# A change to a kernel

A Trainium2 kernel in raw Bass. Each change is traced through the code before it is run; then its result is given, and at the end why.

## The inputs

From the reference program:

~~~python
kernel_name = 'mk_conv_seq_d1_conv_nhwc128_r4_9134ee'
~~~

The reference program's inputs, by name, type and shape:

~~~text
x: float32 [8, 16, 128, 32]
L0_conv_g1: float32 [32]
L0_conv_b1: float32 [32]
L0_conv_qkv_w: float32 [32, 96]
L0_conv_qkv_b: float32 [96]
L0_conv_rpb: float32 [441, 4]
L0_conv_proj_w: float32 [32, 32]
L0_conv_proj_b: float32 [32]
L0_conv_g2: float32 [32]
L0_conv_b2: float32 [32]
L0_conv_fc1_w: float32 [32, 128]
L0_conv_fc1_b: float32 [128]
L0_conv_fc2_w: float32 [128, 32]
L0_conv_fc2_b: float32 [32]
~~~

## The kernel

This version passes the check below. Parts that the changes do not touch are left out, as marked.

~~~python
from contextlib import ExitStack
import concourse.bass as bass
from concourse import mybir
B, H, W, C = 8, 16, 128, 32
HEADS, HD = 4, 8
WH, WW, SHIFT = 4, 32, 2
TOK = WH * WW
GW = W // WW
NG = H // WH
WPI = GW * NG
F = 4 * C
IMG = WPI * C
SCALE = HD ** -0.5
EPS = 1e-5
SLOT_PARTS = ((0, 0, 0, 1, 2, 1), (2, 1, 0, 0, 0, 1))
HIGH, MID, LOW = 0, 1, 2
AUX = 6
NBUF = 3
ROW = GW * 2 * NG * TOK
PAIRS = B * WPI // 2
PPI = WPI // 2
GROUPS = PAIRS // 2
OCTETS = PAIRS // 4
LEAD = 4
AV_LAG = 2
NPROB = 4
_WIDTHS = dict(g1=1, b1=1, qkb=1, qks=1, colscale=128, wqk=128, ident=128, id3=32,
# ... lines 28 to 32 left out
NPCOL = _at
PSPLIT = PCOL["g2"][0]
def swin_kernel(nc, x, params, rel_i_in, rel_j_in, aux_in, scratch, rel_scratch, out):
    fp32, bf16 = mybir.dt.float32, mybir.dt.bfloat16
    ALU, ACT, AX = mybir.AluOpType, mybir.ActivationFunctionType, mybir.AxisListType
    with ExitStack() as ctx:
        def sb(name, shape, dt=fp32):
            return ctx.enter_context(nc.sbuf_tensor(name, shape, dt))
        def sem(name):
            return ctx.enter_context(nc.semaphore(name))
        def two(name):
            return [sem(name + "0"), sem(name + "1")]
        X = sb("X", [128, B * IMG])
        par = sb("par", [128, NPCOL])
        def P(name):
            lo, hi = PCOL[name]
            return par[:, lo:hi]
# ... lines 50 to 80 left out
        yT2 = sb("yT2", [128, B, 512])
        va = sb("va", [128, 2, 16 + WPI * HEADS * 32])
        m_parts = sb("m_parts", [128, 2, 2, 32])
        m_rows = sb("m_rows", [32, 2, TOK], bf16)
        prob = sb("prob", [128, NPROB, 1024])
        oT = sb("oT", [128, 512])
        rec = sb("rec", [128, 32])
        onorm = sb("onorm", [128, 256])
        onT = sb("onT", [128, 256])
        m_tok = sb("m_tok", [128, 512])
        xT = sb("xT", [128, 512])
        res = sb("res", [128, 2, IMG])
        hT = [t[:, 2, :].bitcast(fp32) for t in (q_rows, k_rows)]
        def psum(name, cols):
            return ctx.enter_context(nc.psum_tensor(name, [128, cols], fp32))
        ps1, ps2, pq = psum("ps1", 1024), psum("ps2", 1024), psum("pq", 1024)
        pav, pch = psum("pav", 512), psum("pch", 512)
        Q0, Q1 = pq[:, 0:512], pq[:, 512:1024]
        FC1 = (ps1, pq, ps2)
        def first_home(j):
            return ps2 if j in (1, 3) else ps1
        def mlp_home(m, lo):
            return (pav, pch)[m % 2] if m < B - 1 else (Q1 if lo else Q0)
        d_x = [sem(f"d_x{b}") for b in range(B)]
        d_par, d_reli, d_relj = two("d_par"), sem("d_reli"), sem("d_relj")
        d_relraw, d_relscr = sem("d_relraw"), sem("d_relscr")
        d_aux = [sem(f"d_aux{i}") for i in range(NBUF)]
        d_scr = [sem("d_scr_hi"), sem("d_scr_mid"), sem("d_scr_lo")]
        d_first, d_aux_first = sem("d_first"), sem("d_aux_first")
        sel_zero, sel_ready, sel_done = sem("sel_zero"), sem("sel_ready"), sem("sel_done")
        q_first, k_first, k_last, lo_first = sem("q_first"), sem("k_first"), sem("k_last"), sem("lo_first")
        d_qk = [sem(f"d_qk{i}") for i in range(NBUF)]
        d_m = two("d_m")
# ... lines 114 to 123 left out
        yTp_done = two("yTp_done")
        yT_done, yT2_done, xpb_done, xmb_done = sem("yT_done"), sem("yT2_done"), sem("xpb_done"), sem("xmb_done")
        qk_done, hi_done, rest_done = sem("qk_done"), sem("hi_done"), sem("rest_done")
        mid_done, lo_done, vp_done, va_done = sem("mid_done"), sem("lo_done"), sem("vp_done"), sem("va_done")
        s1_done, max_done, mT_done = sem("s1_done"), sem("max_done"), sem("mT_done")
        mhi_done, mmid_done, mrow_done = sem("mhi_done"), sem("mmid_done"), sem("mrow_done")
        s2_done, exp_done, av_done = sem("s2_done"), sem("exp_done"), sem("av_done")
        oT_done, otok_done, rec_done, on_done = sem("oT_done"), sem("otok_done"), sem("rec_done"), sem("on_done")
        onTp_done, onT_done, proj_done, x2_done = (sem("onTp_done"), sem("onT_done"), sem("proj_done"),
                                                   sem("x2_done"))
# ... lines 134 to 137 left out
        def after(eng, s, count):
            if count > 0:
                eng.wait_ge(s, count)
        def first_norm(n):
            return (1, 0) if n == 1 else (0, max(n - 1, 0))
        def second_norm(m):
            return 1, m + 1
        def img(b):
            return X[:, b * IMG:(b + 1) * IMG]
        def per_window(t):
            return t.rearrange("p (n c) -> p n c", c=C)
        def slot(n, i):
            return i if n == 0 else 1 - i
        def low_parts(n, i):
            return 2 * n + i if n else 1
        def gather_first(eng, part, qk):
            eng.wait_ge(d_scr[part], 16)
            eng.wait_ge((zero_q, zero_k)[qk][0], 1)
            for s in range(6):
                if SLOT_PARTS[qk][s] == part:
                    dst = (q_rows, k_rows)[qk][s:128:8, 0, :].rearrange("p (a n) -> p a n", n=512)
                    src = scratch[0, part].rearrange("u a k e n -> k e (u a) n")[qk]
                    eng.dma_start(dst[:, 4:8], src[:, 4:8]).then_inc(d_first, 16)
        def window_rows(P_, hh, wi):
            at = ((P_ % PPI // 2 * 2 + hh) * NG + 2 * (P_ % 2) + wi) * TOK
            return slice(at, at + TOK)
        def gathered(n):
            return 16 * (13 * (n // NBUF) + (12 if n % NBUF else 0))
        def gather(eng, n, part, qk):
            eng.wait_ge(d_scr[part], 16 * (n + 1))
            if n >= NBUF:
                eng.wait_ge(s2_done, PPI * (n - NBUF + 1))
            else:
                eng.wait_ge((zero_q, zero_k)[qk][n], 1)
            for s in range(6):
                if SLOT_PARTS[qk][s] == part:
                    dst = (q_rows, k_rows)[qk][s:128:8, n % NBUF, :].rearrange("p (a n) -> p a n", n=512)
                    src = scratch[n % 2, part].rearrange("u a k e n -> k e (u a) n")[qk]
                    eng.dma_start(dst, src).then_inc(d_qk[n % NBUF], 16)
        FIRST = -LEAD
        def max_part(k, t):
            return m_parts[:, k % 2, 0].rearrange("p (e t i) -> p e t i", e=2, t=2)[:, :, t]
        def less_high(k):
            return m_parts[:, k % 2, 1].rearrange("p (e t i) -> p e t i", e=2, t=2)[:, :, 0]
        def max_halves(k):
            return m_parts[:, k % 2, 0].bitcast(bf16)[:, 1::2]
        def first_scores(p, place):
            if place == "end":
                return () if p in (5, 6) else range(p + LEAD + (p > 6), min(p + LEAD + 1 + (p > 6), PAIRS))
            return {(5, "scores"): (9,), (6, "bias"): (10,), (7, "values"): (11,)}.get((p, place), ())
        def first_maxima(p):
            return [j for place in ("values", "bias", "scores", "end") for j in first_scores(p, place)]
        def late_rows(p):
            return p in (2, 4)
        @block.sync
        def _(sp):
            sp.dma_start(img(0), x[:, 0:IMG]).then_inc(d_x[0], 16)
            sp.dma_start(img(1), x[:, IMG:2 * IMG]).then_inc(d_x[1], 16)
            sp.dma_start(par[:, PSPLIT:], params[:, PSPLIT:]).then_inc(d_par[1], 16)
            sp.dma_start(prob[:, 2, 0:512], rel_j_in).then_inc(d_relraw, 16)
            sp.dma_start(img(2), x[:, 2 * IMG:3 * IMG]).then_inc(d_x[2], 16)
            sp.dma_start(prob[:, 0, 0:512], rel_i_in).then_inc(d_reli, 16)
            sp.dma_start(aux_first[:].bitcast(fp32),
                         aux_in.rearrange("k j n -> (k j) n")[:, 0:ROW // 4].rearrange("r (a n) -> a r n", n=256)) \
                .then_inc(d_aux_first, 16)
            def aux_rows(i):
                lo = 0 if i else ROW // 2
                sp.wait_ge(zero_q[i], 1)
                sp.dma_start(q_rows[AUX:128:8, i, lo:].bitcast(fp32), aux_in[0, :, lo // 2:]).then_inc(d_aux[i], 16)
                sp.wait_ge(zero_k[i], 1)
                sp.dma_start(k_rows[AUX:128:8, i, lo:].bitcast(fp32), aux_in[1, :, lo // 2:]).then_inc(d_aux[i], 16)
# ... lines 209 to 214 left out
            def scatter(n, part):
                if n > 2:
                    sp.wait_ge(d_qk[(n - 2) % NBUF], gathered(n - 2))
                if n == 2:
                    sp.wait_ge(d_first, 192)
                sp.wait_ge((hi_done, mid_done, lo_done)[part], low_parts(n, 1) if part == LOW else 2 * n + 2)
                sp.dma_start(scratch[n % 2, part].rearrange("u a k e n -> (a k e) u n"),
                             parts[:, n % 2, part, :, :]).then_inc(d_scr[part], 16)
            def clear_max(n):
                sp.wait_ge(s2_done, PPI * (n - NBUF + 1))
                dst = q_rows[AUX:128:32, n % NBUF, :].bitcast(fp32)
                sp.dma_start(dst, aux_in[0, 0:1, :].to_broadcast([4, ROW // 2])).then_inc(d_qk[n % NBUF], 16)
            def send_max(k):
                b, wx = k // GW, k % GW
                sp.wait_ge(mrow_done, k + 1)
                sp.dma_start(q_rows[AUX:128:32, b % NBUF, wx * 1024:(wx + 1) * 1024],
                             m_rows[:, k % 2, :]).then_inc(d_m[k % 2], 16)
            def scatter_first(part):
                sp.wait_ge((hi_done, mid_done, lo_done)[part], low_parts(0, 1) if part == LOW else 2)
                sp.dma_start(scratch[0, part, 1].rearrange("a k e n -> (a k e) n"),
                             parts[:, 0, part, 1, :]).then_inc(d_scr[part], 16)
# ... lines 236 to 291 left out
        def _(pool):
# ... lines 293 to 295 left out
            def values_home(i):
                pool.memset(va[:, i], 0.0).then_inc(va_ready, 1)
                pool.wait_ge(va_ready, 2 * i + 1)
                pool.memset(va[:, i, 16:].rearrange("p (n c) -> p n c", c=32)[:, :, HD:HD + 1],
                            1.0).then_inc(va_ready, 1)
# ... lines 301 to 312 left out
            def mean_of(t):
                i, seq = t
                pool.wait_ge(sum_done[i], seq + 1)
                after(pool, xc_done[i], seq)
                pool.tensor_scalar(mean[:, i, :], ssum[:, i, :], 1.0 / C, None, ALU.mult).then_inc(mean_done[i], 1)
            def variance_of(t):
                i, seq = t
                pool.wait_ge(vsum_done[i], seq + 1)
                after(pool, rstd_done[i], seq)
                pool.tensor_scalar(var[:, i, :], vsum[:, i, :], 1.0 / C, EPS, ALU.mult, ALU.add).then_inc(var_done[i], 1)
            def center(t, n):
                i, seq = t
                pool.wait_ge(mean_done[i], seq + 1)
                after(pool, yn_done[i], seq)
                pool.tensor_tensor(per_window(xc[:, i, :]), per_window(img(n)),
                                   mean[:, i, :].unsqueeze(2).to_broadcast([128, WPI, C]),
                                   ALU.subtract).then_inc(xc_done[i], 1)
            def power(t):
                i, seq = t
                pool.wait_ge(var_done[i], seq + 1)
                after(pool, yn_done[i], seq)
                pool.tensor_tensor(rstd[:, i, :], var[:, i, :], neghalf[:], ALU.pow).then_inc(rstd_done[i], 1)
            def scale(t):
                i, seq = t
                pool.wait_ge(rstd_done[i], seq + 1)
                pool.wait_ge(xc_done[i], seq + 1)
                if i == 1 and seq:
                    after(pool, yT2_done, seq - 1)
                else:
                    after(pool, yTp_done[i], seq)
                pool.tensor_tensor(per_window(yn[:, i, :]), per_window(xc[:, i, :]),
                                   rstd[:, i, :].unsqueeze(2).to_broadcast([128, WPI, C]),
                                   ALU.mult).then_inc(yn_done[i], 1)
            def low_part(n, i):
                pool.wait_ge(mid_done, 2 * n + i + 1)
                after(pool, d_scr[LOW], 16 * (n - 1))
                u = slot(n, i)
                pool.tensor_tensor(parts[:, n % 2, LOW, u, :], rest[:, u, :], parts[:, n % 2, MID, u, :],
                                   ALU.subtract).then_inc(lo_done, 1)
            def square(t):
                i, seq = t
                pool.wait_ge(xc_done[i], seq + 1)
                pool.wait_ge(vsum_done[i], seq)
                pool.tensor_tensor(sq[:, i, :], xc[:, i, :], xc[:, i, :], ALU.mult).then_inc(sq_done[i], 1)
            def add_proj_bias(b):
                pool.wait_ge(pb_ready, 1)
                pool.wait_ge(xc_done[first_norm(b)[0]], first_norm(b)[1] + 1)
                pool.tensor_tensor(per_window(img(b)), per_window(img(b)),
                                   pb[:].unsqueeze(1).to_broadcast([128, WPI, C]), ALU.add).then_inc(xpb_done, 1)
            def add_mlp_bias(m):
                pool.wait_ge(xc_done[1], m + 2)
                pool.tensor_tensor(per_window(img(m)), per_window(img(m)),
                                   P("fc2b").unsqueeze(1).to_broadcast([128, WPI, C]), ALU.add).then_inc(xmb_done, 1)
            power(first_norm(0))
            power(first_norm(1))
# ... lines 368 to 411 left out
        def _(dve):
            dve.memset(zero[:], 0.0).then_inc(zero_ready, 1)
            dve.memset(k_rows[:, 0, ROW // 2:].bitcast(fp32), 0.0).then_inc(zero_k[0], 1)
            def sums(t, n):
                i, seq = t
                after(dve, xc_done[i], seq)
                dve.tensor_reduce(ssum[:, i, :], per_window(img(n)), AX.X, ALU.add).then_inc(sum_done[i], 1)
            def means(t, n):
                i, seq = t
                sums(t, n)
                dve.wait_ge(sum_done[i], seq + 1)
                dve.tensor_scalar(mean[:, i, :], ssum[:, i, :], 1.0 / C, None, ALU.mult).then_inc(mean_done[i], 1)
            def square_sums(t):
                i, seq = t
                dve.wait_ge(sq_done[i], seq + 1)
                after(dve, rstd_done[i], seq)
                dve.tensor_reduce(vsum[:, i, :], per_window(sq[:, i, :]), AX.X, ALU.add).then_inc(vsum_done[i], 1)
            def variances(t):
                i, seq = t
                square_sums(t)
                dve.wait_ge(vsum_done[i], seq + 1)
                dve.tensor_scalar(var[:, i, :], vsum[:, i, :], 1.0 / C, EPS, ALU.mult, ALU.add).then_inc(var_done[i], 1)
            def center(t, n):
                i, seq = t
                dve.wait_ge(mean_done[i], seq + 1)
                after(dve, yn_done[i], seq)
                dve.tensor_tensor(per_window(xc[:, i, :]), per_window(img(n)),
                                  mean[:, i, :].unsqueeze(2).to_broadcast([128, WPI, C]),
                                  ALU.subtract).then_inc(xc_done[i], 1)
            def scale(t):
                i, seq = t
                if i == 1 and seq:
                    after(dve, yT2_done, seq - 1)
                dve.wait_ge(rstd_done[i], seq + 1)
                dve.tensor_tensor(per_window(yn[:, i, :]), per_window(xc[:, i, :]),
                                  rstd[:, i, :].unsqueeze(2).to_broadcast([128, WPI, C]),
                                  ALU.mult).then_inc(yn_done[i], 1)
            def remainder(n, i, src):
                if n > 1:
                    dve.wait_ge(lo_done, low_parts(n - 1, i))
                elif n == 1:
                    dve.wait_ge((lo_done, lo_first)[i], 1)
                dve.wait_ge(hi_done, 2 * n + i + 1)
                u = slot(n, i)
                dve.scalar_tensor_tensor(rest[:, u, :], src, qk_bias[:], parts[:, n % 2, HIGH, u, :],
                                         ALU.add, ALU.subtract).then_inc(rest_done, 1)
            def row_max(j):
                k = j // 2
                dve.wait_ge(s1_done, j + 1)
                if j % 2 == 0:
                    after(dve, mT_done, k - 1)
                dst = max_part(k, 0).rearrange("p e (a g) -> p e a g", g=NG)[:, :, :, 2 * (j % 2):2 * (j % 2) + 2]
                dve.tensor_reduce(dst, first_home(j)[:].rearrange("p (a u n) -> p a u n", u=2, n=TOK), AX.X, ALU.max,
                                  negate=True).then_inc(max_done, 1)
            def split_max(k):
                dve.wait_ge(max_done, 2 * k + 2)
                high = max_halves(k).rearrange("p (e t i) -> p e t i", e=2, t=2)[:, :, 0].unsqueeze(3)
                dve.tensor_reduce(less_high(k), high, AX.X, ALU.max, negate=True).then_inc(mhi_done, 1)
                dve.wait_ge(mhi_done, k + 1)
                both = m_parts[:, k % 2].rearrange("p u (e t i) -> p e t i u", e=2, t=2)[:, :, 0]
                dve.tensor_reduce(max_part(k, 1), both, AX.X, ALU.add).then_inc(mmid_done, 1)
            def normalize(q):
                dve.wait_ge(otok_done, q + 1)
                o = pch[:].rearrange("p (n c) -> p n c", c=16)
                after(dve, on_done, q)
                dve.reciprocal(rec[:].unsqueeze(2), o[:, :, HD:HD + 1]).then_inc(rec_done, 1)
                dve.wait_ge(rec_done, q + 1)
                dve.tensor_tensor(onorm[:].rearrange("p (n d) -> p n d", d=HD), o[:, :, 0:HD],
                                  rec[:].unsqueeze(2).to_broadcast([128, 32, HD]), ALU.mult).then_inc(on_done, 1)
            def add_attention(q):
                dve.wait_ge(proj_done, q + 1)
                dve.wait_ge(xpb_done, q // 2 + 1)
                xs = img(q // 2).rearrange("p (g t c) -> p t g c", g=NG, t=GW)[:, 2 * (q % 2):2 * (q % 2) + 2]
                dve.tensor_tensor(xs, xs, pch[:, 0:256].rearrange("p (t g c) -> p t g c", t=2, g=NG),
                                  ALU.add).then_inc(x2_done, 1)
            def mlp_tokens(m, lo=0, hi=512):
                dve.wait_ge(fc2_done, m + 1 + lo // 256)
                after(dve, res_done, m)
                dve.transpose(m_tok[:, lo:hi], mlp_home(m, lo)[:, lo:hi]).then_inc(mtok_done, 1)
            def add_residual(m, lo=0, hi=512):
                dve.wait_ge(mtok_done, m + 1 + lo // 256)
                dve.wait_ge(xmb_done, m + 1)
                after(dve, d_out[m % 2], 16 * (m // 2))
                dve.tensor_tensor(res[:, m % 2, lo:hi], m_tok[:, lo:hi], img(m)[:, lo:hi], ALU.add).then_inc(res_done, 1)
            def channels_second(m):
                i, seq = second_norm(m)
                dve.wait_ge(yn_done[i], seq + 1)
                dve.transpose(yT2[:, m, :], yn[:, i, :]).then_inc(yT2_done, 1)
            def square(t):
                i, seq = t
                dve.wait_ge(xc_done[i], seq + 1)
                after(dve, vsum_done[i], seq)
                dve.tensor_tensor(sq[:, i, :], xc[:, i, :], xc[:, i, :], ALU.mult).then_inc(sq_done[i], 1)
# ... lines 505 to 516 left out
            dve.scalar_tensor_tensor(qk_bias[:], P("qkb"), P("qks"), ps1[:, 0:1], ALU.mult,
                                     ALU.add).then_inc(b_ready, 1)
            variances(first_norm(1))
            scale(first_norm(0))
# ... lines 521 to 534 left out
            dve.wait_ge(b_ps, 2)
            dve.tensor_scalar(v_bias[:], Q0[:, 0:128], P("vb"), None, ALU.add).then_inc(b_ready, 1)
            dve.wait_ge(mid_done, 1)
            dve.wait_ge(rest_done, 1)
            dve.tensor_tensor(parts[:, 0, LOW, 0, :], rest[:, 0, :], parts[:, 0, MID, 0, :], ALU.subtract) \
                .then_inc(lo_first, 1)
            dve.tensor_tensor(f_bias[:], Q0[:, 128:129], P("fc1b"), ALU.add).then_inc(b_ready, 1)
            dve.wait_ge(pb_ps, 1)
            dve.tensor_tensor(pb[:], Q0[:, 256:256 + C], P("pb"), ALU.add).then_inc(pb_ready, 1)
            dve.wait_ge(sel_done, 1)
            dve.tensor_copy(k_rows[:, 0, 0:1024], ps2[:]).then_inc(k_first, 1)
            dve.wait_ge(sel_done, 2)
            dve.tensor_copy(k_rows[:, 0, 1024:1536], pch[:]).then_inc(k_first, 1)
            row_max(0)
            row_max(1)
# ... lines 550 to 556 left out
            def copy_oT(q):
                dve.wait_ge(av_done, 4 * q + 4)
                dve.wait_ge(otok_done, q)
                dve.tensor_copy(oT[:], pav[:]).then_inc(oT_done, 1)
            def copy_onT(q):
                dve.wait_ge(onTp_done, q + 1)
                dve.wait_ge(proj_done, q)
                dve.tensor_copy(onT[:], pch[:, 0:256]).then_inc(onT_done, 1)
            for p in range(PAIRS):
                b, s = p // PPI, p % PPI
# ... lines 567 to 578 left out
                if s == 4 and 0 <= b - 1 < B - 2:
                    dve.wait_ge(x2_done, 2 * b)
                    sums(second_norm(b - 1), b - 1)
                if s == 5 and 3 <= b + 3 < B:
# ... lines 583 to 591 left out
                if s == 4 and b == B - 1:
                    dve.wait_ge(x2_done, 2 * b)
                    means(second_norm(b - 1), b - 1)
                    center(second_norm(b - 1), b - 1)
# ... lines 596 to 603 left out
            add_attention(OCTETS - 1)
            dve.wait_ge(x2_done, OCTETS)
            means(second_norm(B - 1), B - 1)
            center(second_norm(B - 1), B - 1)
# ... lines 608 to 625 left out
        def _(act):
            def square(t):
                i, seq = t
                act.wait_ge(xc_done[i], seq + 1)
                after(act, vsum_done[i], seq)
                act.activation(sq[:, i, :], xc[:, i, :], ACT.Square).then_inc(sq_done[i], 1)
            def copy_yT(n, src):
                i, seq = first_norm(n)
                act.wait_ge(yTp_done[i], seq + 1)
                after(act, vp_done, n - 1)
                act.activation(yT[:, n % 2, :], src, ACT.Copy).then_inc(yT_done, 1)
            def high_part(n, i, src):
                act.wait_ge(qk_done, n + 1)
                after(act, d_scr[HIGH], 16 * (n - 1))
                act.activation(parts[:, n % 2, HIGH, slot(n, i), :], src, ACT.Identity,
                               bias=qk_bias[:]).then_inc(hi_done, 1)
            def middle_part(n, i):
                act.wait_ge(rest_done, 2 * n + i + 1)
                after(act, d_scr[MID], 16 * (n - 1))
                act.activation(parts[:, n % 2, MID, slot(n, i), :], rest[:, slot(n, i), :], ACT.Copy).then_inc(mid_done, 1)
            def values(n):
                act.wait_ge(vp_done, n + 1)
                after(act, av_done, PPI * (n - 1))
                dst = va[:, n % 2, 16:].rearrange("p (u i c) -> p u i c", u=2, c=32)[:, :, :, 0:HD]
                src = pq[:].rearrange("p (u x) -> p u x", u=2)[:, :, 0:256].rearrange("p u (i c) -> p u i c", c=HD)
                act.activation(dst, src, ACT.Copy).then_inc(va_done, 1)
            def max_rows(k):
                act.wait_ge(mT_done, k + 1)
                after(act, d_m[k % 2], 16 * (k // 2))
                act.activation(m_rows[:, k % 2, :], Q1[0:32, 0:TOK], ACT.Copy).then_inc(mrow_done, 1)
            def exponential(j):
                act.wait_ge(s2_done, j + 1)
                after(act, av_done, j - NPROB + 1)
                act.activation(prob[:, j % NPROB, :], ps2[:], ACT.Exp).then_inc(exp_done, 1)
            def gelu(m, half):
                act.wait_ge(fc1_done, 2 * m + half + 1)
                after(act, fc2_done, m - 1)
                act.activation(hT[m % 2][:, 1024 * half:1024 * (half + 1)], FC1[(2 * m + half) % 3][:], ACT.Gelu,
                               bias=f_bias[:]).then_inc(gelu_done, 1)
# ... lines 665 to 677 left out
            act.activation(rel_parts[:, HIGH, :], rel_raw, ACT.Copy).then_inc(relj_hi, 1)
            copy_yT(0, Q0)
            act.wait_ge(relj_rest, 1)
            act.activation(rel_parts[:, MID, :], rel_rest, ACT.Copy).then_inc(relj_mid, 1)
# ... lines 682 to 684 left out
            act.wait_ge(b_ready, 1)
            high_part(0, 0, pch[:])
            high_part(0, 1, pav[:])
            middle_part(0, 0)
            copy_yT(1, Q1)
            middle_part(0, 1)
            act.wait_ge(sel_done, 1)
            act.activation(q_rows[:, 0, 0:1024], ps1[:], ACT.Copy).then_inc(q_first, 1)
            act.wait_ge(sel_done, 2)
            act.activation(k_rows[:, 0, 1536:2048], pav[:], ACT.Copy).then_inc(k_last, 1)
            act.activation(q_rows[:, 0, 1024:2048], pq[:], ACT.Copy).then_inc(q_first, 1)
            square(first_norm(2))
            gather_first(act, MID, 0)
            gather_first(act, MID, 1)
            for p in range(FIRST, PAIRS):
                b, s = p // PPI, p % PPI
                n = b + 2
                if p >= 0 and n < B:
                    if s == 0:
                        copy_yT(n, Q0)
                    if s == 1:
                        high_part(n, 0, Q1)
                    if s == 2:
                        high_part(n, 1, Q0)
                if p % 4 == 3 and 0 <= (p - 7) // 4 < OCTETS:
                    q = (p - 7) // 4
                    act.wait_ge(onTp_done, q + 1)
                    after(act, proj_done, q)
                    act.activation(onT[:], pch[:, 0:256], ACT.Copy).then_inc(onT_done, 1)
                if s == 5 and 1 <= b + 1 < B:
                    if b == 0:
                        act.wait_ge(va_ready, 4)
                    values(b + 1)
                if p % 4 == 1 and 0 <= (p - 5) // 4 < OCTETS:
                    q = (p - 5) // 4
                    act.wait_ge(av_done, 4 * q + 4)
                    after(act, otok_done, q)
                    act.activation(oT[:], pav[:], ACT.Copy).then_inc(oT_done, 1)
                if p % 2 == 0 and 0 <= (p + 2) // 2 < GROUPS and not late_rows(p):
                    max_rows((p + 2) // 2)
                if 0 <= p < PAIRS:
# ... lines 726 to 732 left out
                if p == -1:
                    act.wait_ge(va_ready, 2)
                    values(0)
                    high_part(1, 0, pav[:])
                    high_part(1, 1, pch[:])
                    middle_part(1, 0)
                    middle_part(1, 1)
# ... lines 740 to 747 left out
            act.wait_ge(fc1_done, 2 * B)
            for lo in (0, 256):
                dst = hT[(B - 1) % 2][:, 1024:2048].rearrange("p (w n) -> p w n", n=512)[:, :, lo:lo + 256]
                src = FC1[(2 * B - 1) % 3][:].rearrange("p (w n) -> p w n", n=512)[:, :, lo:lo + 256]
                act.activation(dst, src, ACT.Gelu, bias=f_bias[:]).then_inc(gelu_done, 1)
        @block.tensor
        def _(pe):
            def transpose_first(n, dst):
                i, seq = first_norm(n)
                pe.wait_ge(yn_done[i], seq + 1)
                for g in range(NG):
                    mm = pe.transpose(dst[:, 128 * g:128 * (g + 1)], yn[:, i, 128 * g:128 * (g + 1)], P("ident"))
                mm.then_inc(yTp_done[i], 1)
            def project_qk(n, banks):
                pe.wait_ge(yT_done, n + 1)
                for c in range(2):
                    for u in range(2):
                        rows, cols = slice(64 * u, 64 * (u + 1)), slice(64 * c, 64 * (c + 1))
                        mm = pe.matmul(banks[u][cols, :], wqk[rows, cols], yT[rows, n % 2, :], start=True, stop=True)
                mm.then_inc(qk_done, 1)
            def project_v(n):
                pe.wait_ge(mrow_done, max(PPI * n // 2, 1))
                for g in range(NG):
                    for c in range(2):
                        at = 128 * g + 64 * c
                        for u in range(2):
                            rows = slice(64 * u, 64 * (u + 1))
                            mm = pe.matmul((Q0, Q1)[u][64 * c:64 * (c + 1), 64 * g:64 * (g + 1)],
                                           yT[rows, n % 2, at:at + 64], wv[rows, rows], start=True, stop=True)
                mm.then_inc(vp_done, 1)
            def transpose_max(k):
                pe.wait_ge(mmid_done, k + 1)
                if k:
                    pe.wait_ge(mrow_done, k)
                    pe.wait_ge(va_done, min((2 * k + 1) // PPI + 1, B))
                if k % 4 == 2 and 2 <= (k + 2) // 4 + 1 < B:
                    pe.wait_ge(rest_done, 2 * ((k + 2) // 4 + 1) + 1)
                else:
                    pe.wait_ge(yT_done, 2)
                pe.matmul(Q1[0:32, 0:TOK], max_halves(k), ident_b[:], start=True, stop=True).then_inc(mT_done, 1)
            def bias_s1(j):
                home = first_home(j)
                if j < 2:
                    pe.wait_ge(q_first, 1)
                    pe.wait_ge(k_first, 1)
                elif j < LEAD:
                    after(pe, max_done, j - 1)
                else:
                    pe.wait_ge(max_done, j)
                for c in range(2):
                    for e in range(2):
                        pe.matmul(home[64 * c:64 * (c + 1), 512 * e:512 * (e + 1)],
                                  ident_b[64 * e:64 * (e + 1), 64 * e:64 * (e + 1)],
                                  rel_i[64 * e:64 * (e + 1), c].unsqueeze(2).to_broadcast([64, 2, 2, TOK]),
                                  start=True, stop=False)
            def scores_s1(j):
                b, home = j // PPI, first_home(j)
                if j == 2:
                    pe.wait_ge(q_first, 2)
                    pe.wait_ge(k_first, 2)
                    pe.wait_ge(k_last, 1)
                if j == 4:
                    pe.wait_ge(d_first, 192)
                if j == (0 if b else 4) + PPI * b and b < NBUF:
                    pe.wait_ge(d_aux[b], 32)
                if j % PPI == 0 and b:
                    pe.wait_ge(d_qk[b % NBUF], gathered(b))
                for hh in range(2):
                    for wi in range(2):
                        rows = window_rows(j, hh, wi)
                        at = 256 * hh + 128 * wi
                        for c in range(2):
                            half = slice(rows.start + 64 * c, rows.start + 64 * (c + 1))
                            for e in range(2):
                                mm = pe.matmul(home[64 * c:64 * (c + 1), 512 * e + at:512 * e + at + TOK],
                                               q_rows[64 * e:64 * e + 64, b % NBUF, half],
                                               k_rows[64 * e:64 * e + 64, b % NBUF, rows],
                                               start=False, stop=hh == 1 and wi == 1)
                mm.then_inc(s1_done, 1)
            def bias_s2(j):
                if j == 0:
                    pe.wait_ge(max_done, LEAD)
                    pe.wait_ge(d_relj, 16)
                    pe.wait_ge(ident_ready, 2)
                after(pe, exp_done, j)
                for e in range(2):
                    for c in range(GW):
                        pe.matmul(ps2[32 * c:32 * (c + 1), 512 * e:512 * (e + 1)], id3_b[0:96, :],
                                  rel_j[0:96, c, e].unsqueeze(2).to_broadcast([96, 2, 2, TOK]),
                                  start=True, stop=False)
            def scores_s2(j):
# ... lines 839 to 841 left out
                for hh in range(2):
                    for wi in range(2):
                        rows = window_rows(j, hh, wi)
                        at = 256 * hh + 128 * wi
                        for c in range(2):
                            half = slice(rows.start + 64 * c, rows.start + 64 * (c + 1))
                            for e in range(2):
                                mm = pe.matmul(ps2[64 * c:64 * (c + 1), 512 * e + at:512 * e + at + TOK],
                                               k_rows[64 * e:64 * e + 64, b % NBUF, half],
                                               q_rows[64 * e:64 * e + 64, b % NBUF, rows],
                                               start=False, stop=hh == 1 and wi == 1)
                mm.then_inc(s2_done, 1)
            def weighted_values(j):
                b = j // PPI
                if j % PPI == 0:
                    pe.wait_ge(va_done, b + 1)
                if j % 4 == 0:
                    after(pe, oT_done, j // 4)
                if j == 0:
                    pe.wait_ge(rest_done, 4)
                pe.wait_ge(exp_done, j + 1)
                for wi in range(2):
                    g, wx = 2 * (j % 2) + wi, j % PPI // 2
                    for h in range(HEADS):
                        at = 16 * (1 - wi) + (((wx // 2 * NG + g) * 2 + wx % 2) * HEADS + h) * 32
                        src = (h % 2) * 512 + (h // 2) * 256 + wi * 128
                        mm = pe.matmul(pav[32 * h:32 * (h + 1), 128 * (j % 4):128 * (j % 4 + 1)],
                                       va[:, b % 2, at:at + 32], prob[:, j % NPROB, src:src + 128],
                                       start=wi == 0, stop=wi == 1)
                mm.then_inc(av_done, 1)
            def fc1(m):
                pe.wait_ge(yT2_done, m + 1)
                if m == 0:
                    pe.wait_ge(max_done, PAIRS)
                    pe.wait_ge(mrow_done, GROUPS)
                    pe.wait_ge(va_done, B)
                else:
                    pe.wait_ge(gelu_done, 2 * m - 1)
                if m == 1:
                    pe.wait_ge(exp_done, PAIRS)
                for wx in range(GW):
                    bank = FC1[(2 * m + wx // 2) % 3][:, 512 * (wx % 2):512 * (wx % 2 + 1)]
                    mm = pe.matmul(bank, w1[32 * wx:32 * (wx + 1), :], yT2[32 * wx:32 * (wx + 1), m, :], start=True,
                                   stop=True)
                    if wx % 2 == 1:
                        mm.then_inc(fc1_done, 1)
            def fc2_last():
                pe.wait_ge(xT_done, 1)
                for lo in (0, 256):
                    pe.matmul(mlp_home(B - 1, lo)[:, lo:lo + 256], P("ident"), xT[:, lo:lo + 256], start=True, stop=False)
                for half in range(2):
                    lo, hi = 256 * half, 256 * (half + 1)
                    pe.wait_ge(gelu_done, 2 * B + half)
                    for wx in range(GW):
                        mm = pe.matmul(mlp_home(B - 1, lo)[32 * wx:32 * (wx + 1), lo:hi], P("w2"),
                                       hT[(B - 1) % 2][:, 512 * wx + lo:512 * wx + hi], start=False, stop=True)
                    mm.then_inc(fc2_done, 1)
            def fc2(m):
                pe.wait_ge(gelu_done, 2 * m + (2 if m < B - 1 else 0))
                if m == 0:
                    pe.wait_ge(oT_done, OCTETS)
                elif m == 1:
                    pe.wait_ge(x2_done, OCTETS)
                elif m < B - 1:
                    pe.wait_ge(mtok_done, m - 1)
# ... lines 907 to 909 left out
                for lo, hi in parts_of:
                    for wx in range(GW):
                        mm = pe.matmul(mlp_home(m, lo)[32 * wx:32 * (wx + 1), lo:hi], P("w2"),
                                       hT[m % 2][:, 512 * wx + lo:512 * wx + hi], start=True, stop=True)
                    mm.then_inc(fc2_done, 1)
            pe.wait_ge(w_ready, 1)
            mm = pe.matmul(ps1[:, 0:1], wqk_c[0:64, :], P("b1")[0:64, :], start=True, stop=True)
            mm.then_inc(b_ps, 1)
            def keep_busy(count, home):
                for _ in range(count):
                    pe.matmul(home, P("ident"), P("ident"), start=True, stop=True)
            def select_rows(blocks, homes, spare=0):
                for part in (3, HIGH, MID, LOW):
                    if spare and part == LOW:
                        pe.wait_ge(yT_done, 2)
                        keep_busy(spare, Q1[:, 0:128])
                    if part < 3:
                        pe.wait_ge((hi_done, mid_done, lo_first)[part], 1)
                    for qk in range(2):
                        for i, a in enumerate(blocks):
                            rows = slice(32 * a, 32 * a + 32)
                            src = aux_first[rows, :] if part == 3 else parts[rows, 0, part, 0, :]
                            mm = pe.matmul(homes[qk][i], sel[rows, qk, part, :], src, start=part == 3, stop=part == LOW)
                mm.then_inc(sel_done, 1)
            keep_busy(10, ps2[:, 0:128])
            transpose_first(0, Q0)
            keep_busy(2, Q1[:, 0:128])
            pe.wait_ge(w_ready, 2)
            project_qk(0, (pch[:], pav[:]))
            pe.wait_ge(w_ready, 4)
            pe.wait_ge(b_ready, 1)
            pe.wait_ge(yT_done, 1)
            pe.matmul(Q0[:, 0:128], P("wv"), b1wide[:], start=True, stop=True)
            pe.matmul(Q0[:, 128:129], P("w1")[0:32, :], P("b2")[0:32, :], start=True, stop=True).then_inc(b_ps, 1)
            transpose_first(1, Q1)
            pe.wait_ge(sel_ready, 8)
            pe.wait_ge(d_aux_first, 16)
            select_rows((0, 1), ((ps1[:, 0:512], ps1[:, 512:1024]), (ps2[:, 0:512], ps2[:, 512:1024])), spare=1)
            pe.wait_ge(b_ready, 3)
            pe.matmul(Q0[:, 256:256 + C], v_bias[:], P("wpb"), start=True, stop=True).then_inc(pb_ps, 1)
            keep_busy(2, Q1[:, 0:128])
            pe.wait_ge(pb_ready, 1)
            pe.wait_ge(yT_done, 2)
            pe.wait_ge(hi_done, 2)
            pe.wait_ge(rest_done, 2)
            select_rows((2, 3), ((Q0, Q1), (pch[:], pav[:])))
            pe.wait_ge(reli_ready, 1)
            pe.wait_ge(ident_ready, 1)
            def tokens_first(q):
                pe.wait_ge(oT_done, q + 1)
                after(pe, x2_done, q)
                for u in range(4):
                    mm = pe.transpose(pch[:, 128 * u:128 * (u + 1)], oT[:, 128 * u:128 * (u + 1)], P("ident"))
                mm.then_inc(otok_done, 1)
            def channels_first(q):
                pe.wait_ge(on_done, q + 1)
                for t in range(2):
                    mm = pe.transpose(pch[:, 128 * t:128 * (t + 1)], onorm[:, 128 * t:128 * (t + 1)], P("ident"))
                mm.then_inc(onTp_done, 1)
            def project_out(q):
                pe.wait_ge(onT_done, q + 1)
                for t in range(2):
                    mm = pe.matmul(pch[:, 128 * t:128 * (t + 1)], onT[:, 128 * t:128 * (t + 1)], P("wp"),
                                   start=True, stop=True)
                mm.then_inc(proj_done, 1)
            for p in range(FIRST, PAIRS):
                b, s = p // PPI, p % PPI
                n = b + 2
                def first_ahead(place):
                    for j in first_scores(p, place) if p >= 0 else ():
                        bias_s1(j)
                        scores_s1(j)
                if p % 4 == 3 and 0 <= (p - 7) // 4 < OCTETS:
                    channels_first((p - 7) // 4)
                if p % 4 == 0 and 0 <= (p - 8) // 4 < OCTETS:
                    project_out((p - 8) // 4)
                if p >= 0 and n < B:
                    if s == 0 and b:
                        pe.wait_ge(va_done, n - 1)
                        transpose_first(n, Q0)
                    if s == 1:
                        pe.wait_ge(mrow_done, (p - 1 + 2) // 2 + 1)
                        project_qk(n, (Q0, Q1))
                if p % 4 == 2 and 0 <= (p - 6) // 4 < OCTETS:
                    tokens_first((p - 6) // 4)
                if s == 5 and 1 <= b + 1 < B:
                    if n < B:
                        pe.wait_ge(rest_done, 2 * n + 2)
                    project_v(b + 1)
                if p > 6 and p % 2 == 0 and (p + 2) // 2 < GROUPS:
                    transpose_max((p + 2) // 2)
                first_ahead("values")
                if p < 0:
                    bias_s1(p + LEAD)
                    scores_s1(p + LEAD)
                if p == -3:
                    pe.wait_ge(q_first, 2)
                    keep_busy(3, Q0[:, 0:128])
                if p == -1:
                    project_v(0)
                if 0 <= p - AV_LAG < PAIRS:
                    weighted_values(p - AV_LAG)
                first_ahead("bias")
                if 0 <= p < PAIRS:
                    bias_s2(p)
                if p in (-2, 0, 6):
                    transpose_max((p + 2) // 2)
                if p == -2:
                    pe.wait_ge(k_first, 2)
                    pe.wait_ge(k_last, 1)
                    project_qk(1, (pch[:], pav[:]))
                first_ahead("scores")
                if 0 <= p < PAIRS:
                    scores_s2(p)
                if p == 0:
                    pe.wait_ge(va_done, n - 1)
                    transpose_first(n, Q0)
                first_ahead("end")
                if late_rows(p):
                    transpose_max((p + 2) // 2)
                if p == PAIRS - 2:
                    fc1(0)
            project_out(OCTETS - 2)
            weighted_values(PAIRS - 2)
            weighted_values(PAIRS - 1)
            tokens_first(OCTETS - 1)
            fc1(1)
            channels_first(OCTETS - 1)
            fc2(0)
            project_out(OCTETS - 1)
            fc1(2)
            fc2(1)
# ... lines 1042 to 1045 left out
def _to_tokens(x):
    import numpy as np
    x = np.roll(x, (-SHIFT, -SHIFT), axis=(1, 2))
    x = x.reshape(B, NG, WH, GW, WW, C).transpose(2, 4, 0, 1, 3, 5)
    return np.ascontiguousarray(x.reshape(TOK, B * IMG))
def _from_tokens(y):
    import numpy as np
    y = y.reshape(WH, WW, B, NG, GW, C).transpose(2, 3, 0, 4, 1, 5).reshape(B, H, W, C)
    return np.ascontiguousarray(np.roll(y, (SHIFT, SHIFT), axis=(1, 2)))
def _pack(p):
    import numpy as np
    a = np.zeros((128, NPCOL), np.float32)
    def put(name, v):
        lo, hi = PCOL[name]
        a[:, lo:hi] = v
    def part(name):
        lo, hi = PCOL[name]
        return a[:, lo:hi]
    for n, k in (("g1", "g1"), ("b1", "b1"), ("g2", "g2"), ("b2", "b2")):
        put(n, np.tile(p[k], GW)[:, None])
    put("fc1b", p["fc1_b"][:, None])
    scale = np.tile(np.repeat([SCALE, 1.0], 16), 4).astype(np.float32)
    put("qks", scale[:, None])
    put("colscale", scale[None, :])
    put("vb", np.tile(p["qkv_b"][2 * C:], GW)[:, None])
# ... lines 1071 to 1073 left out
    put("w1", np.tile(p["fc1_w"], (GW, 1)))
    put("w2", p["fc2_w"])
    put("id3", np.tile(np.eye(32, dtype=np.float32), (4, 1)))
    wqk, wv, wp, qkb = part("wqk"), part("wv"), part("wp"), part("qkb")
# ... lines 1078 to 1088 left out
    for gp in range(2):
# ... lines 1090 to 1094 left out
def _rel(rpb):
    import numpy as np
    t = rpb.T.reshape(2, 2, 2 * WH - 1, 2 * WW - 1)
    y, xx = np.divmod(np.arange(TOK), WW)
    dy, dx = y[:, None] - y[None, :] + WH - 1, xx[:, None] - xx[None, :] + WW - 1
    full = t[:, :, dy, dx]
    by_i = full.transpose(1, 2, 0, 3).reshape(2, 2, 64, 2, TOK).transpose(0, 2, 1, 3, 4)
    by_j = full.transpose(3, 1, 0, 2)
    return [np.ascontiguousarray(by_i.reshape(TOK, 512)), np.ascontiguousarray(by_j.reshape(TOK, 512))]
# ... lines 1104 to 1118 left out
    both = np.stack([q, k]).reshape(2, 16, ROW)
# ... lines 1120 to 1122 left out
def kernel(**inputs):
# ... lines 1124 to 1130 left out
    ins = [nc.dram_tensor(k, v.shape, mybir.dt.float32, kind="ExternalInput").ap() for k, v in arrays.items()]
    scratch = nc.dram_tensor("slots", (2, 3, 2, 4, 2, 16, 512), mybir.dt.bfloat16, kind="Internal").ap()
    out = nc.dram_tensor("y_tok", (TOK, B * IMG), mybir.dt.float32, kind="ExternalOutput").ap()
    rel_scratch = nc.dram_tensor("bias_parts", (3, 32, GW, 512), mybir.dt.bfloat16, kind="Internal").ap()
# ... lines 1135 to 1138 left out
~~~

## The check

Each version is built for the chip and then run in the instruction-level simulator with its race detector on. The run must end, and the outputs must be finite and agree with the reference within bounds. A version can fail by a data race, a semaphore race, a deadlock, NaN or inf, wrong values, a read of memory that it has not written, or a refusal by the build. The simulator fills memory that was never written with NaN and refuses most reads of bytes that still belong to an earlier tile.

## Change 1, to the kernel above

~~~diff
--- before.py
+++ after.py
@@ -93,9 +93,11 @@
         hT = [t[:, 2, :].bitcast(fp32) for t in (q_rows, k_rows)]
         def psum(name, cols):
             return ctx.enter_context(nc.psum_tensor(name, [128, cols], fp32))
-        ps1, ps2, pq = psum("ps1", 1024), psum("ps2", 1024), psum("pq", 1024)
-        pav, pch = psum("pav", 512), psum("pch", 512)
-        Q0, Q1 = pq[:, 0:512], pq[:, 512:1024]
+        ps1, ps2, pqc = psum("ps1", 1024), psum("ps2", 1024), psum("pq", 1536)
+        pav = psum("pav", 512)
+        pq, pch = pqc[:, 0:1024], pqc[:, 1024:1536]
+        po = pqc[:, 512:1536].rearrange("p (g x) -> p g x", g=NG)[:, :, 0:2 * C]
+        Q1, Q0 = pq[:, 0:512], pq[:, 512:1024]
         FC1 = (ps1, pq, ps2)
         def first_home(j):
             return ps2 if j in (1, 3) else ps1
@@ -187,6 +189,8 @@
             return {(5, "scores"): (9,), (6, "bias"): (10,), (7, "values"): (11,)}.get((p, place), ())
         def first_maxima(p):
             return [j for place in ("values", "bias", "scores", "end") for j in first_scores(p, place)]
+        def rows_behind_bias(p):
+            return p in (-2, 0, 6) or p > 0 and p % PPI == 0 and p // PPI + 2 < B
         def late_rows(p):
             return p in (2, 4)
         @block.sync
@@ -482,8 +486,10 @@
                 dve.wait_ge(proj_done, q + 1)
                 dve.wait_ge(xpb_done, q // 2 + 1)
                 xs = img(q // 2).rearrange("p (g t c) -> p t g c", g=NG, t=GW)[:, 2 * (q % 2):2 * (q % 2) + 2]
-                dve.tensor_tensor(xs, xs, pch[:, 0:256].rearrange("p (t g c) -> p t g c", t=2, g=NG),
-                                  ALU.add).then_inc(x2_done, 1)
+                src = po.rearrange("p g (t c) -> p t g c", c=C)
+                if q >= OCTETS - 2:
+                    src = pch[:, 0:256].rearrange("p (t g c) -> p t g c", t=2, g=NG)
+                dve.tensor_tensor(xs, xs, src, ALU.add).then_inc(x2_done, 1)
             def mlp_tokens(m, lo=0, hi=512):
                 dve.wait_ge(fc2_done, m + 1 + lo // 256)
                 after(dve, res_done, m)
@@ -701,7 +707,7 @@
                 n = b + 2
                 if p >= 0 and n < B:
                     if s == 0:
-                        copy_yT(n, Q0)
+                        copy_yT(n, Q1 if b else Q0)
                     if s == 1:
                         high_part(n, 0, Q1)
                     if s == 2:
@@ -760,19 +766,21 @@
                 mm.then_inc(yTp_done[i], 1)
             def project_qk(n, banks):
                 pe.wait_ge(yT_done, n + 1)
+                after(pe, x2_done, 2 * n - 5)
                 for c in range(2):
                     for u in range(2):
                         rows, cols = slice(64 * u, 64 * (u + 1)), slice(64 * c, 64 * (c + 1))
                         mm = pe.matmul(banks[u][cols, :], wqk[rows, cols], yT[rows, n % 2, :], start=True, stop=True)
                 mm.then_inc(qk_done, 1)
             def project_v(n):
+                after(pe, x2_done, 2 * n - 2)
                 pe.wait_ge(mrow_done, max(PPI * n // 2, 1))
                 for g in range(NG):
                     for c in range(2):
                         at = 128 * g + 64 * c
                         for u in range(2):
                             rows = slice(64 * u, 64 * (u + 1))
-                            mm = pe.matmul((Q0, Q1)[u][64 * c:64 * (c + 1), 64 * g:64 * (g + 1)],
+                            mm = pe.matmul((Q1, Q0)[u][64 * c:64 * (c + 1), 64 * g:64 * (g + 1)],
                                            yT[rows, n % 2, at:at + 64], wv[rows, rows], start=True, stop=True)
                 mm.then_inc(vp_done, 1)
             def transpose_max(k):
@@ -782,6 +790,8 @@
                     pe.wait_ge(va_done, min((2 * k + 1) // PPI + 1, B))
                 if k % 4 == 2 and 2 <= (k + 2) // 4 + 1 < B:
                     pe.wait_ge(rest_done, 2 * ((k + 2) // 4 + 1) + 1)
+                elif k % 4 == 1 and 2 < (k + 3) // 4 + 1 < B:
+                    pe.wait_ge(yT_done, (k + 3) // 4 + 2)
                 else:
                     pe.wait_ge(yT_done, 2)
                 pe.matmul(Q1[0:32, 0:TOK], max_halves(k), ident_b[:], start=True, stop=True).then_inc(mT_done, 1)
@@ -875,6 +885,7 @@
                     pe.wait_ge(max_done, PAIRS)
                     pe.wait_ge(mrow_done, GROUPS)
                     pe.wait_ge(va_done, B)
+                    pe.wait_ge(x2_done, OCTETS - 2)
                 else:
                     pe.wait_ge(gelu_done, 2 * m - 1)
                 if m == 1:
@@ -952,7 +963,7 @@
             pe.wait_ge(yT_done, 2)
             pe.wait_ge(hi_done, 2)
             pe.wait_ge(rest_done, 2)
-            select_rows((2, 3), ((Q0, Q1), (pch[:], pav[:])))
+            select_rows((2, 3), ((Q1, Q0), (pch[:], pav[:])))
             pe.wait_ge(reli_ready, 1)
             pe.wait_ge(ident_ready, 1)
             def tokens_first(q):
@@ -968,9 +979,24 @@
                 mm.then_inc(onTp_done, 1)
             def project_out(q):
                 pe.wait_ge(onT_done, q + 1)
+                if q >= OCTETS - 2:
+                    for t in range(2):
+                        mm = pe.matmul(pch[:, 128 * t:128 * (t + 1)], onT[:, 128 * t:128 * (t + 1)], P("wp"),
+                                       start=True, stop=True)
+                    mm.then_inc(proj_done, 1)
+                    return
+                b = q // 2 + 1
+                if q % 2 == 0:
+                    pe.wait_ge(va_done, min(b + 1, B))
+                elif b + 2 < B:
+                    pe.wait_ge(rest_done, 2 * (b + 2) + 2)
                 for t in range(2):
-                    mm = pe.matmul(pch[:, 128 * t:128 * (t + 1)], onT[:, 128 * t:128 * (t + 1)], P("wp"),
-                                   start=True, stop=True)
+                    for c in range(2):
+                        at = 128 * t + 64 * c
+                        for gp in range(2):
+                            rows = slice(64 * gp, 64 * (gp + 1))
+                            mm = pe.matmul(po[64 * c:64 * (c + 1), 2 * gp:2 * gp + 2, C * t:C * (t + 1)],
+                                           onT[rows, at:at + 64], P("wp")[rows, rows], start=True, stop=True)
                 mm.then_inc(proj_done, 1)
             for p in range(FIRST, PAIRS):
                 b, s = p // PPI, p % PPI
@@ -986,7 +1012,8 @@
                 if p >= 0 and n < B:
                     if s == 0 and b:
                         pe.wait_ge(va_done, n - 1)
-                        transpose_first(n, Q0)
+                        pe.wait_ge(mrow_done, p // 2 + 1)
+                        transpose_first(n, Q1)
                     if s == 1:
                         pe.wait_ge(mrow_done, (p - 1 + 2) // 2 + 1)
                         project_qk(n, (Q0, Q1))
@@ -996,7 +1023,7 @@
                     if n < B:
                         pe.wait_ge(rest_done, 2 * n + 2)
                     project_v(b + 1)
-                if p > 6 and p % 2 == 0 and (p + 2) // 2 < GROUPS:
+                if p > 6 and p % 2 == 0 and (p + 2) // 2 < GROUPS and not rows_behind_bias(p):
                     transpose_max((p + 2) // 2)
                 first_ahead("values")
                 if p < 0:
@@ -1012,7 +1039,7 @@
                 first_ahead("bias")
                 if 0 <= p < PAIRS:
                     bias_s2(p)
-                if p in (-2, 0, 6):
+                if rows_behind_bias(p):
                     transpose_max((p + 2) // 2)
                 if p == -2:
                     pe.wait_ge(k_first, 2)
~~~

### Trace

1. Hunks in order.
 - PSUM: `pq` and `pch` become views of one 1536-column tensor `pqc`. `po` is a strided view over columns 512:1536, and `Q0`/`Q1` exchange halves.
 - New predicate `rows_behind_bias`.
 - `add_attention` reads `po` for q < 14, `pch` otherwise.
 - ACT `copy_yT(n, ...)` reads `Q1` when b > 0.
 - `project_qk` and `project_v` gain `x2_done` waits. `project_v` uses `(Q1, Q0)`.
 - `transpose_max` gains a `yT_done` case.
 - `fc1(0)` waits `x2_done` 14.
 - The second `select_rows` uses `(Q1, Q0)`.
 - `project_out` becomes eight K=64 matmuls into `po`, with new waits.
 - `transpose_first` goes to `Q1` behind `mrow_done`.
 - `transpose_max` moves behind `bias_s2` for some p.

2. Constants: NG=4, GW=4, WPI=16, PPI=8, PAIRS=64, GROUPS=32, OCTETS=16. Banks: ps1 0-1, ps2 2-3, pqc 4-6, pav 7, eight in all. So Q1 is bank 4, Q0 bank 5, pch bank 6. `po` has g of 256 columns, 64 used: g 0,1 in Q0 at columns 0 and 256; g 2,3 in pch at 0 and 256. `pq` and `pch` are now access patterns, and their slices and `rearrange` are uses that `img(b)` and `Q0` already receive.

3. Do the users of whole `pq` still agree? `values` takes u=0 from bank 4 and u=1 from bank 5; `project_v` writes `(Q1, Q0)[u]`, the same order. `q_rows[:, 0, 1024:2048]` copies `pq[:]`, blocks 2 then 3; `select_rows` puts block 2 in Q1 and block 3 in Q0. Order kept. The other printed users go by name, so writer and reader moved together; `FC1[1]` is used whole on both sides.

4. Arithmetic of `project_out`. In `oT`, column block u is j%4 and rows are (h, 16·wi + d). After `normalize`, onorm columns run (u, h, wi, d); `onT` rows for block t are (u%2, h, wi, d). Window row g is 2·(j%2)+wi, so rows 64gp:64gp+64 feed only g = 2gp, 2gp+1. That is `P("wp")[rows, rows]` if wp is block diagonal in 64s. Its fill is in `_pack`, left out; only `for gp in range(2)` shows. Output `po[64c.., 2gp:2gp+2, C*t:C*(t+1)]` is 2×32 = 64 columns, matching rhs. `add_attention` reads `"p g (t c) -> p t g c"`, matching `xs`. The DVE operation has one PSUM input.

5. Row tiles: gp=0 (rows 0-63) writes only bank 5, gp=1 only bank 6. The Trainium skill's PSUM page warns that different row tiles may not write one bank at once; this split keeps them apart. All matmuls are `start=True` and none accumulates, so clearing bits over the bank harms no sum.

6. Trip b=1, p=8, s=0. `project_out(0)`: q even, b'=1, waits `va_done` 2. `values(1)`, issued at p=5, has therefore read both halves. Does anything else still read Q0? The remainders of image 2 ended before `project_v(1)`, through `rest_done` 6. pch: `onT_done` 1 means the copy from pch is over. Then `transpose_first(3, Q1)` waits `va_done` 2 and `mrow_done` 5. The last Q1 user before it is `transpose_max(4)` at p=6, read by `max_rows(4)`, whose count is 5. Exact.

7. Still p=8: `transpose_max(5)` now stands behind `bias_s2(8)`. It waits `mrow_done` 5, `va_done` (11//8)+1=2, and for k%4==1: (5+3)//4+1=3, so `yT_done` 4, that is `copy_yT(3)` finished with Q1. ACT runs `copy_yT` at the head of iteration 8 and `max_rows(5)` later in it, so no cycle shows: PE gives the transpose first. At b=5 the value is 7 < 8, wait `yT_done` 8. At p=48, k=25 gives 8, the else branch; no `transpose_first` runs there and the old placement holds.

8. p=9: `project_qk(3, (Q0, Q1))` waits `yT_done` 4, `x2_done` 1, `mrow_done` 6. The first frees Q1 of the copy, the second frees Q0 of `add_attention(0)`, the third frees Q1 of `max_rows(5)`. At n=2 the added count is -1: no wait, and no projection has run by p=1. Could PE block DVE? Calls of `add_attention` inside the DVE loop are left out, yet `sums` at s=4 waits `x2_done` 2b in the same iteration where PE projects q=2b-1. That places odd-q additions at or before that point in p%4==0 iterations. The even ones presumably follow the same pattern, the first needing nothing from PE after p=8.

9. p=12, s=4: `project_out(1)` waits `rest_done` 2·3+2=8. Both remainders of image 3, and the `hi_done` they wait for, are then done, so Q0 is free. Is this wait too early? ACT's `high_part(n, 1, Q0)` runs at s=2; the printed `project_v` required the same count at s=5. The calls of `remainder` are in left-out DVE lines. Had the second one stood behind `add_attention` of s=4, a cycle would follow. The printed lines do not show this; `transpose_max` at s=2 already needs the first remainder, and ACT's data for the second is ready then.

10. p=13: `project_v(2)` waits `x2_done` 2, so additions 0 and 1 are over, and `mrow_done` 8 frees Q1 of `transpose_max(7)`. The next `transpose_max(8)` at p=14 waits `va_done` (17//8)+1=3, matching `values(2)`. pch: `tokens_first(q)` waits `x2_done` q, which covers `po`'s pch half before bank 6 is rewritten.

11. Late trips. p=48: q=10, `va_done` min(7,8)=7. p=52: q=11, b'=6, no rest wait; `tokens_first(11)` at p=50 waited `x2_done` 11, so Q0 is free. p=53: `project_v(7)` waits 12. p=56: q=12 waits `va_done` 8. p=60: q=13, after `tokens_first(13)`. p=62: `tokens_first(14)` waits 14, and `fc1(0)`, which overwrites Q0, also waits 14. q=14 and 15 use pch alone, because Q0 then belongs to the MLP; reader and writer share the test `q >= OCTETS - 2`.

12. Prologue: the second `select_rows` waits `pb_ready` and `yT_done` 2, covering the Q0 and Q1 readers. `project_v(0)` at p=-1 follows `mrow_done` 1; `project_v(1)` has count 0 and no projection before it. At p=0 `transpose_first(2, Q0)` and ACT's `Q1 if b else Q0` agree on Q0. `after` skips counts that are not positive, so n=0 and n=1 gain nothing.

13. Weighing: every bank reuse traced has a count that matches its last reader, and the data layout agrees on both sides. The riskiest new access is `project_out` writing Q0 between the projections of an image; it closes on `va_done` b+1 or `rest_done` 2(b+2)+2 before, and on `after(pe, x2_done, 2 * n - 5)` or `2 * n - 2` after. The remaining doubt is a deadlock through unseen placement of `remainder`. The forecast is a pass.

Verdict before the run: it passes the check (chance of passing: 83 in 100).

### Result

The version passed the check. It also gave the right result on a Trainium2 chip.

## Why change 1 passed

A near version failed with a data race:

~~~text
PsumBankConflict: PSUM bank conflict (core 0): DVE READ(pq) and the earlier PE WRITE(pq) both use PSUM bank 5, partitions 0-31, and nothing orders them: the earlier instruction is PE instruction #634 and engine DVE is only synchronized with PE instructions through #629.
Prior Instruction I-2795 :  PE Matmult wait:S[yT_done]>=2 out=[dt.float32@pq_set+512:[[1536, 32], [1, 128]]] in=[dt.bfloat16@ident_b_set:[[128, 128], [1, 128]], dt.bfloat16@m_parts_set+129:[[256, 128], [2, 32]]] start_tensor_calc=True stop_tensor_calc=True tile_size=(128, 32) tile_position=(0, 0)  update:S[mT_done]++1
[cut]
~~~

From that version to this one (the hunks that bear on the fault; 7 others are left out):

~~~diff
--- before.py
+++ after.py
@@ -97,6 +97,6 @@
         pav = psum("pav", 512)
         pq, pch = pqc[:, 0:1024], pqc[:, 1024:1536]
-        po = pqc[:, 512:1536].rearrange("p (g x) -> p g x", g=NG)[:, :, 128:128 + 2 * C]
-        Q0, Q1 = pq[:, 0:512], pq[:, 512:1024]
+        po = pqc[:, 512:1536].rearrange("p (g x) -> p g x", g=NG)[:, :, 0:2 * C]
+        Q1, Q0 = pq[:, 0:512], pq[:, 512:1024]
         FC1 = (ps1, pq, ps2)
         def first_home(j):
@@ -706,5 +708,5 @@
                 if p >= 0 and n < B:
                     if s == 0:
-                        copy_yT(n, Q0)
+                        copy_yT(n, Q1 if b else Q0)
                     if s == 1:
                         high_part(n, 0, Q1)
@@ -1009,5 +1013,6 @@
                     if s == 0 and b:
                         pe.wait_ge(va_done, n - 1)
-                        transpose_first(n, Q0)
+                        pe.wait_ge(mrow_done, p // 2 + 1)
+                        transpose_first(n, Q1)
                     if s == 1:
                         pe.wait_ge(mrow_done, (p - 1 + 2) // 2 + 1)
~~~

The easiest break is PE reusing a bank while DVE still reads `po` in `add_attention`. `project_out(0)` runs at p=8. In the same iteration PE runs `transpose_first(3, ...)` and `transpose_max(5)`, and neither waits for `x2_done`.

`Q1, Q0 = pq[:, 0:512], pq[:, 512:1024]` prevents the clash. `po` starts at column 512, so it lies in `Q0` (bank 5) and `pch` (bank 6). `transpose_max` writes `Q1`, bank 4. Since `transpose_first` would otherwise write `Q0`, it now writes `Q1`, and `copy_yT` reads it there.

The near version had `Q0, Q1`. Its message shows PE writing `pq_set+512`, bank 5, behind `yT_done>=2` with an update of `mT_done`: that is `transpose_max`. Its 128 columns missed `po`'s 128:192, yet the bank was shared. The DVE read is likely `add_attention(0)`. The gap from #629 to #634 fits the last matmul of `project_out(0)`, four transposes, then `transpose_max(5)`.

The deciding rule is the Trainium skill's PSUM page: two engines must not touch one bank and quadrant at once, even at disjoint columns. The message agrees. Before the change, `project_out` wrote only `pch`, apart from `Q1`.

The trace in hindsight. The forecast was right. Step 2 decided it, placing `Q1` in bank 4 and `po` in banks 5 and 6, with steps 6, 7, 10 and 11 counting the waits. The trace never set `transpose_max` against the DVE read of `po`, the pair of the near version's failure; that closing is only implied by step 2.

Step 4 rested on left-out `_pack`, and steps 8 and 9 on left-out DVE calls, with "presumably follow the same pattern" a guess. The pass settles that no deadlock came from those calls and that the blocks of `wp` suit the split on the check's inputs.

To carry over. When a matmul output moves into a PSUM bank that other work shares, list every PE write and every ACT access to PSUM that can run between its producer and the end of its DVE read, and check each for another bank, another quadrant or a wait, even where the columns are disjoint.
